# A change to a kernel

A Trainium2 kernel in raw Bass for eight cores. Each change is traced through the code before it is run; then its result is given, and at the end why.

## The inputs

From the reference program:

~~~python
kernel_name = 'mk_conv_preact_d1_conv_nchw192_9b1ea6'
_drawn_inputs = setup_inputs
def setup_inputs(seed: int = 0):
    np.random.seed(seed)
    _w = jnp.asarray
    def _rec_inputs():
        import jax
        import jax.numpy as jnp
        _gk = jax.random.key(seed)
        x = -0.0002221 + 1 * jax.random.normal(jax.random.fold_in(_gk, 1), (2, 192, 256, 256), jnp.float32)
        return x
    x = _rec_inputs()
    def _L0_conv_setup():
        import jax, jax.numpy as jnp
        import numpy as np
        DIM = 192
        HEADS = 8
        EPS = 1e-12
        def _l2norm(t):
            n = jnp.sqrt(jnp.sum(t * t, axis=-1, keepdims=True))
            return t / jnp.maximum(n, EPS)
        key = jax.random.key(seed)
        k1, k2, k3, k4 = jax.random.split(key, 4)
        b, c, h, w = (2, DIM, 256, 256)
        x = jax.random.normal(k1, (b, c, h, w), dtype=jnp.float32)
        qkv_w = jax.random.normal(k2, (3 * c, c), dtype=jnp.float32) * (1.0 / np.sqrt(c))
        dw_w = jax.random.normal(k3, (3 * c, 1, 3, 3), dtype=jnp.float32) * (1.0 / 3.0)
        proj_w = jax.random.normal(k4, (c, c), dtype=jnp.float32) * (1.0 / np.sqrt(c))
        temperature = jnp.ones((HEADS, 1, 1), dtype=jnp.float32)
        return {'x': x, 'qkv_w': qkv_w, 'dw_w': dw_w, 'proj_w': proj_w, 'temperature': temperature}
    _L0_conv_all = _L0_conv_setup()
    _L0_conv_in = {k: v for k, v in _L0_conv_all.items() if k in ('qkv_w', 'dw_w', 'proj_w', 'temperature', )}
    del _L0_conv_all
    return {
        "x": x,
        "L0_conv_qkv_w": _L0_conv_in["qkv_w"],
        "L0_conv_dw_w": _L0_conv_in["dw_w"],
        "L0_conv_proj_w": _L0_conv_in["proj_w"],
        "L0_conv_temperature": _L0_conv_in["temperature"],
    }
def setup_inputs(seed=0):
    import zlib
    import numpy as np
    out = dict(_drawn_inputs(seed))
    spreads = {'L0_conv_temperature': (1.0, 0.2)}
    factors = {}
    for name, (base, spread) in spreads.items():
        noise = np.random.default_rng([zlib.crc32(name.encode()), seed]).standard_normal(out[name].shape)
        drawn = base * np.exp(spread * noise) if base else spread * noise
        out[name] = jnp.asarray(drawn.astype(out[name].dtype))
    for name, factor in factors.items():
        out[name] = (out[name] * factor).astype(out[name].dtype)
    return out
~~~

## The kernel

This version passes the check below. Parts that the changes do not touch are left out, as marked.

~~~python
from contextlib import ExitStack
import numpy as np
from concourse import mybir
ALU = mybir.AluOpType
ACT = mybir.ActivationFunctionType
F32 = mybir.dt.float32
AX_X = mybir.AxisListType.X
CORES = 8
P = 128
BATCH, C, H, W = 2, 192, 256, 256
HEADS, HC = 8, 24
CHUNKS = 8
ROWS1 = H // CHUNKS
ROW_GROUPS, CHUNK_GROUPS = 2, 2
ROWS2 = ROWS1 // ROW_GROUPS
OWN = CHUNKS // CHUNK_GROUPS
REST = C - P
SETS1, SETS2 = ROWS1 + 2, ROWS2 + 2
PAD = W + 2
LQ, LK = HC * OWN, HC * CHUNKS
GROUP = 32
MAIN_HEADS = P // GROUP
EXTRA = GROUP - HC
OUT_COLS = W + W // 2
LATE_HEADS = [6, 7, 4, 5]
HALF_HEADS = {"rest": [6, 7, 6, 7], "extra": [4, 5, 4, 5]}
GROUPS = 32
GN_EPS, NORM_EPS = 1e-5, 1e-12
BN = 512
# ... lines 30 to 35 left out
GN_RING = 4
BANK = 512
DMA = 16
TAPS = [(dy, dx) for dy in range(3) for dx in range(3)]
LAST = len(TAPS) - 1
CHUNK_HALVES, ROW_PAIRS = "own chunks, others", "even rows, odd rows"
TILES = {"k0": (8, C, None), "q0": (4, 0, None), "k_rest": (4, C + P, CHUNK_HALVES), "q_rest": (4, P, ROW_PAIRS),
         "v0": (8, 2 * C, None), "v_rest": (4, 2 * C + P, CHUNK_HALVES)}
NAMES = list(TILES)
SLOTS = {name: n for name, (n, _, _) in TILES.items()}
STAGE1, STAGE2 = NAMES[:4], NAMES[4:]
FIRST_SLOT = {name: sum(SLOTS[m] for m in NAMES[:i]) for i, name in enumerate(NAMES)}
ALL_SLOTS = sum(SLOTS.values())
QK_SLOTS = sum(SLOTS[m] for m in STAGE1)
# ... lines 50 to 62 stand in the diff
        tiles = STAGE2 if g >= SETS1 else ["q_rest"] + DVE_TILES if g % 2 else DVE_TILES
        return [(g, m, j) for m in tiles for j in range(SLOTS[m] // 2)]
    first1 = fills(0) + fills(1) + fills(2)
    steps1 = [fills(r + 3) for r in range(ROWS1)]
    steps1[-1] += fills(SETS1 + 1) + fills(SETS1 + 2)
    steps2 = [fills(SETS1 + r + 3) if r + 3 < SETS2 else [] for r in range(ROWS2 + 1)]
# ... lines 69 to 73 left out
def small_fill_schedule():
    order = []
# ... lines 76 to 86 left out
def late_schedule():
    order = [("attn", 0, j) for j in range(4)]
# ... lines 89 to 99 left out
def conv_preact_core(nc, x_img, x_k, x_v, x_own, w_qkv_t, taps_in, proj_in, temperature, ident_in, group_avg_in, group_sel_in,
# ... lines 101 to 110 left out
    def first_set(tile):
        return 0 if tile in STAGE1 else SETS1
    k_norms = nc.dram_tensor("k_norms", [C, CHUNKS], F32).ap()
    q_norms = nc.dram_tensor("q_norms", [C, OWN], F32).ap()
    with ExitStack() as ctx:
        nc.disable_value_cache = True
        ctx.enter_context(nc.allow_non_contiguous_dma("norms of a few KB are permuted"))
        def sb(name, shape, dt=F32):
            return ctx.enter_context(nc.sbuf_tensor(name, shape, dt))
        def sem(name):
            return ctx.enter_context(nc.semaphore(name))
# ... lines 122 to 129 stand in the diff
        gn_scale, gn_shift = sb("gn_scale", [P, 2]), sb("gn_shift", [P, 2])
        u_bias = sb("u_bias", [P, len(TILES)])
        edge_bias = sb("edge_bias", [P, 2, ALL_SLOTS])
        pair_diag = sb("pair_diag", [P, 2, 3, P])
        sq_part = sb("sq_part", [P, QK_SLOTS, ROWS1])
        sumsq = sb("sumsq", [P, QK_SLOTS])
        odd_sumsq = sb("odd_sumsq", [REST, SLOTS["q_rest"]])
        nrm = sb("nrm", [P, 4, QK_SLOTS])
        row_scale = sb("row_scale", [LQ, HEADS])
        soft = sb("soft", [LQ, 4, HEADS])
# ... lines 140 to 170 stand in the diff
        bn = qk_mem[:, 0:GN_PER_PARTITION * W // BN * 6].rearrange("p (k s) -> p k s", s=6)
        k_scale = u_mem[0:LQ, u_start["q_rest"]:u_start["q_rest"] + HEADS * LK].rearrange("p (h n) -> p h n", h=HEADS)
        at = u_mem[:, u_start["q_rest"]:u_start["q_rest"] + 2 * CHUNKS * P].rearrange("p (s n) -> p s n", n=P)
        at_main = at[:, 0:CHUNKS]
        at_half = {"rest": at[:, CHUNKS:CHUNKS + OWN], "extra": at[:, CHUNKS + OWN:]}
        attended = [qk_mem[:, n * HEADS * W:(n + 1) * HEADS * W].rearrange("p (b w) -> p b w", b=4) for n in range(2)]
        proj = u_mem[:, u_start["k_rest"]:u_start["k_rest"] + HEADS * C].rearrange("p (h o) -> p h o", h=HEADS)
        v_extra = [u_mem[:, a:a + OWN * W].rearrange("p (s w) -> p s w", w=W)
                   for a in (u_start["k_rest"] + HEADS * C, u_start["k_rest"] + HEADS * C + OWN * W)]
        psum = ctx.enter_context(nc.psum_tensor("psum", [P, 8, BANK], F32))
        def small_bank(f):
            return psum[:, 2 + small_index[f] % 2, :]
        def late_bank(f):
            return psum[:, 2 + late_index[f] % LATE_BANKS, :]
        consts_loaded, late_consts_loaded = sem("consts_loaded"), sem("late_consts_loaded")
        gn_loaded = [sem(f"gn_loaded{q}") for q in range(GN_RING)]
        gn_read, gn_step, gn_dve = sem("gn_read"), sem("gn_step"), sem("gn_dve")
        gn_pe, gn_act = sem("gn_pe"), sem("gn_act")
# ... lines 189 to 197 stand in the diff
        scores_done = sem("scores_done")
        sums_ready, roots_ready, norms_ready, norm_step = sem("sums_ready"), sem("roots_ready"), sem("norms_ready"), sem("norm_step")
        norms_stored, scales_loaded = sem("norms_stored"), sem("scales_loaded")
        logits_ready, max_ready, exps_ready, soft_step, attn_ready = (sem("logits_ready"), sem("max_ready"), sem("exps_ready"),
                                                                     sem("soft_step"), sem("attn_ready"))
        proj_loaded, at_zeroed, attn_transposed = sem("proj_loaded"), sem("at_zeroed"), sem("attn_transposed")
        extra_copied = [sem("extra_copied0"), sem("extra_copied1")]
        half_attended, attended_made, projected, late_evac = (sem("half_attended"), sem("attended_made"), sem("projected"),
                                                              sem("late_evac"))
# ... lines 207 to 217 stand in the diff
            x_gn = x_img.rearrange("c h w -> (c h) w").rearrange("(p r) w -> p r w", p=P)
            def gn_load(k):
                r, n = GN_PARTS[k]
                sp.dma_start(gn_in[k % GN_RING][:, 0:n * W], x_gn[:, r:r + n, :]).then_inc(gn_loaded[k % GN_RING], DMA)
            def load_set(g):
                if g >= 2:
                    sp.wait_ge(u_ready, set_count(g - 2))
                source, t = (x_k, g) if g < SETS1 else (x_v, g - SETS1)
                sp.dma_start(x_ring[:, g % 2, :, :], source[:, t, :, :]).then_inc(x_loaded[g % 2], DMA)
            for k in range(GN_RING):
                gn_load(k)
            for k in range(GN_RING, len(GN_PARTS)):
                sp.wait_ge(gn_read, k - GN_RING + 1)
                gn_load(k)
            for tile, source in ((group_avg[:, :], group_avg_in), (group_sel[:, :, :], group_sel_in),
                                 (w_main[:, :], w_qkv_t[0:P, :]), (w_rest[0:REST, :], w_qkv_t[P:C, :]),
                                 (w_rest[REST:P, :], w_qkv_t[P:C, :]), (edge_mask[:, :, :], edge_mask_in)):
                sp.dma_start(tile, source).then_inc(consts_loaded, DMA)
            load_set(0)
            load_set(1)
            for tile, source in ((taps[:, :, :], taps_in), (ident[:, :], ident_in),
                                 (temp[:, :], temperature.partition_broadcast(LQ))):
                sp.dma_start(tile, source).then_inc(late_consts_loaded, DMA)
            def copy_input(r):
                sp.dma_start(out[:, r], x_own[:, r]).then_inc(input_copied, DMA)
            for g in range(2, SETS1 + 4):
                load_set(g)
                if g % 2 and 5 <= g < 5 + 2 * ROWS2:
                    copy_input((g - 5) // 2)
            def load_proj():
                sp.wait_ge(taps_done["k_rest"], tap_count("k_rest", ROWS1 - 1, LAST))
# ... lines 249 to 255 stand in the diff
                    sp.wait_ge(attended_made, 4 * (r - 1))
                sp.wait_ge(taps_done["v0"], tap_count("v0", r, LAST))
                copy_extra(r, "v0", [((GROUP * j + HC, OWN * half), REST * half + (EXTRA * j if j < 3 else GROUP))
                                     for half in range(2) for j in range(4)])
                sp.wait_ge(taps_done["v_rest"], tap_count("v_rest", r, LAST))
                copy_extra(r, "v_rest", [((REST * half + GROUP * j + HC, 0), REST * half + GROUP + EXTRA * (j + 1))
                                         for half in range(2) for j in range(2)])
            def store_norms():
                sp.wait_ge(norms_ready, 1)
                inv = nrm[:, 3]
                at = FIRST_SLOT
                sp.dma_start(k_norms[0:P, :], inv[:, at["k0"]:at["k0"] + CHUNKS]).then_inc(norms_stored, DMA)
                for half in range(2):
                    sp.dma_start(k_norms[P:C, OWN * half:OWN * (half + 1)],
                                 inv[REST * half:REST * (half + 1), at["k_rest"]:at["k_rest"] + CHUNKS // 2]).then_inc(norms_stored, DMA)
                sp.dma_start(q_norms[0:P, :], inv[:, at["q0"]:at["q0"] + OWN]).then_inc(norms_stored, DMA)
                sp.dma_start(q_norms[P:C, :], inv[0:REST, at["q_rest"]:at["q_rest"] + OWN]).then_inc(norms_stored, DMA)
                sp.wait_ge(norms_stored, 5 * DMA)
                sp.dma_start(row_scale[:, :], q_norms.rearrange("(h c) s -> (c s) h", h=HEADS)).then_inc(scales_loaded, DMA)
                sp.wait_ge(small_ready, small_index["row_pair", ROWS1 - 2, 1] + 1)
                sp.dma_start(u_mem[0:LQ, u_start["q_rest"]:u_start["q_rest"] + HEADS * LK],
                             k_norms.rearrange("(o c) s -> o (c s)", o=1).partition_broadcast(LQ)).then_inc(scales_loaded, DMA)
            load_proj()
            for r in range(ROWS2 + 1):
                if r:
                    gather_extra(r - 1)
                if r + 4 < SETS2:
                    load_set(SETS1 + r + 4)
                if r == 1:
                    store_norms()
            for q in range(2):
# ... lines 287 to 311 stand in the diff
                    pool.memset(logits_mem[0:LQ, HEADS * LK:], 0.0).then_inc(at_zeroed, 1)
                for n in attended_in(r):
                    add_out(n)
        @block.tensor
        def _(pe):
            pe.wait_ge(consts_loaded, CONSTS * DMA)
            pe.wait_ge(gn_dve, 1)
            pe.matmul(psum[:, 0, 0:2], group_avg[:, :], gn[:, 0:2], start=True, stop=True).then_inc(gn_pe, 1)
            pe.wait_ge(gn_dve, 2)
            pe.matmul(psum[:, 1, 0:2], group_sel[:, 0, :], gn[:, 4:6], start=True, stop=True)
            pe.matmul(psum[:, 1, 2:4], group_sel[:, 1, :], gn[:, 4:6], start=True, stop=True).then_inc(gn_pe, 1)
            pe.wait_ge(gn_dve, 4)
            pe.wait_ge(weights_scaled, 2)
            def biases(tiles, bank, at=0):
                for i, m in enumerate(tiles, at):
                    n, col, halves = TILES[m]
                    rows, parts = (REST, 2) if halves else (P, 1)
                    for half in range(parts):
                        bias = bank[rows * half:rows * (half + 1), i:i + 1]
                        pe.matmul(bias, w_main[:, col:col + rows], gn_shift[:, 0:1], start=True, stop=False)
                        mm = pe.matmul(bias, w_rest[0:REST, col:col + rows], gn_shift[0:REST, 1:2], start=False, stop=True)
# ... lines 333 to 335 left out
            def first_conv(fills):
                for pair in (fills[n:n + 2] for n in range(0, len(fills), 2)):
                    last = []
# ... lines 339 to 365 left out
            def convolve_row_pair(r, j):
# ... lines 367 to 369 left out
                pe.wait_ge(u_evac, u_count(r + 3, "q_rest"))
                free_small(f)
                for n in range(6):
                    ahead, dx = n // 3, n % 3
                    mm = pe.matmul(small_bank(f), pair_diag[:, ahead, dx, :],
                                   u["q_rest"][:, (r // 2 + ahead) % U_RING["q_rest"], 2 * j:2 * j + 2, dx:dx + W], start=n == 0, stop=n == 5)
                mm.then_inc(small_ready, 1)
            def convolved(m, r):
                if m in DVE_TILES:
                    pe.wait_ge(taps_done[m], tap_count(m, r, LAST))
                if m == "q_rest":
                    pe.wait_ge(small_evac, small_index["row_pair", r, 1] + 1)
            def to_pixels(m, r, fills):
                for j in fills:
                    f = (m, r, j)
                    if j == 0:
                        convolved(m, r)
                    free_small(f)
                    for a in range(4):
                        if m == "k0":
# ... lines 390 to 396 stand in the diff
                for h in range(HEADS):
                    heads = slice(HC * h, HC * (h + 1))
                    for half in range(2):
                        mm = pe.matmul(psum[0:LQ, 4 + h // 2, LK * (h % 2):LK * (h % 2 + 1)],
                                       q_t[:, r % 2, half, heads, :].rearrange("p c s -> p (c s)"),
                                       k_t[:, half, heads, :].rearrange("p c s -> p (c s)"),
                                       start=r == 0 and half == 0 and h % 2 == 0, stop=r == ROWS1 - 1 and half == 1,
                                       skip_group_check=True)
                mm.then_inc(scores_done, 1)
# ... lines 406 to 424 left out
            for r in range(ROWS1):
# ... lines 426 to 431 left out
                if r == 2:
                    free_small(("bias", 0, 0))
                    biases(STAGE2, small_bank(("bias", 0, 0))).then_inc(small_ready, 1)
# ... lines 435 to 437 left out
            def transpose_attn():
# ... lines 439 to 441 left out
                for j in range(4):
                    bank = late_bank(("attn", 0, j))
                    for i in range(OWN):
                        for g in range(4):
                            if j < 2:
                                h, s = g, OWN * j + i
                            else:
                                h, s = HALF_HEADS["rest" if j == 2 else "extra"][g], OWN * (g // 2) + i
                            mm = pe.matmul(bank[GROUP * g:GROUP * (g + 1), LQ * i:LQ * (i + 1)], by_slot[:, s, HC * h:HC * h + GROUP],
                                           ident[0:LQ, 0:LQ], start=True, stop=True)
# ... lines 452 to 458 stand in the diff
                for s in range(CHUNKS):
                    for j in range(4):
                        f, rows = ("attended", n, j), slice(GROUP * j, GROUP * j + HC)
                        if s == 0:
# ... lines 463 to 469 stand in the diff
                else:
                    pe.wait_ge(half_attended, 4 * (n + 1))
                for s in range(OWN):
                    for j in range(4):
                        part = "rest" if (j < 2) == (phase == 0) else "extra"
                        to = j if phase == 0 else (j + 2) % 4
                        rows = slice(GROUP * j, GROUP * j + HC)
                        mm = pe.matmul(late_bank(("attended", n, to))[:, W:2 * W], at_half[part][rows, s, :], data[part][rows, s, :],
                                       start=phase == 0 and s == 0, stop=phase == 1 and s == OWN - 1)
                        if s == OWN - 1:
                            mm.then_inc(attended_made if phase else half_attended, 1)
            def project(n):
                if n == 0:
                    pe.wait_ge(proj_loaded, DMA)
                order = [(h, j, half) for j in range(4) for half, h in enumerate((j, LATE_HEADS[j]))]
                for i, (h, j, half) in enumerate(order):
                    if half == 0:
                        pe.wait_ge(late_evac, late_index["attended", n, j] + 1)
                    for s in range(OWN):
                        f, rows = ("projected", n, s), slice(GROUP * s, GROUP * s + HC)
                        if i == 0:
                            free_late(f)
                        mm = pe.matmul(late_bank(f)[:, 0:W], proj[rows, h, 0:P], attended[n % 2][rows, j, W * half:W * (half + 1)],
# ... lines 493 to 495 left out
                for i, (h, j, half) in enumerate(order):
                    for s in range(OWN):
                        f, rows = ("projected", n, s), slice(GROUP * s, GROUP * s + HC)
# ... lines 499 to 522 left out
        def _(act):
            def take_u(fills):
                for g, m, j in fills:
                    if g == SETS1 and j == 0:
                        act.wait_ge(bias_ready, 5)
                    if g == 0 and m == STAGE1[1] and j == 0:
                        act.wait_ge(bias_ready, 4)
                    f, t = u_index[g, m, j], g - first_set(m)
                    place = g % 4 if m != "q_rest" else g // 2 % 2
                    if j == 0 and g >= 4:
                        before = g - 4
# ... lines 534 to 543 stand in the diff
                    bank = psum[:, f % 2, :].rearrange("p (s w) -> p s w", s=2)
                    first = 1 if m == "q_rest" else 0
                    if t in (first, (SETS1 if m in STAGE1 else SETS2) - 1):
                        edge = 0 if t == first else 1
                        for s in range(2):
                            slot = FIRST_SLOT[m] + s0 + 2 * s
                            ins = act.activation(rows[:, s], bank[:, s], ACT.Identity, bias=edge_bias[:, edge, slot:slot + 1])
                    else:
                        i = NAMES.index(m)
                        ins = act.activation(rows, bank, ACT.Identity, bias=u_bias[:, i:i + 1])
                    ins.then_inc(u_evac, 1)
            def take_pixels(m, r, fills):
                for j in fills:
                    f = (m, r, j)
                    if m == "k0" and j == 0 and r:
                        act.wait_ge(scores_done, r)
                    if m == "k0":
                        to = k_t[:, j // 2, 0:P, 4 * (j % 2):4 * (j % 2 + 1)]
                    elif m == "k_rest":
                        to = k_t[:, j, P:C, :].rearrange("p c (e s) -> p c e s", e=2)
                    elif m == "q0":
                        to = q_t[:, r % 2, j, 0:P, :]
                    else:
                        to = q_t[:, :, j, P:C, :]
# ... lines 568 to 574 left out
                    act.activation(to, bank, ACT.Identity).then_inc(small_evac, 1)
            def take_row_pair(r, j):
                if j == 0 and r >= 2:
                    used(act, "q_rest", r - 2)
                f = ("row_pair", r, j)
                act.wait_ge(small_ready, small_index[f] + 1)
                act.activation(conv["q_rest"][0][:, 2 * j:2 * j + 2, :], small_bank(f).rearrange("p (s w) -> p s w", s=2),
                               ACT.Identity).then_inc(small_evac, 1)
            def square(m, r):
                if m in DVE_TILES:
# ... lines 585 to 634 stand in the diff
            act.wait_ge(pads_zeroed, 1)
            act.wait_ge(late_consts_loaded, LATE_CONSTS * DMA)
            n = u_count(1, DVE_TILES[-1])
            take_u(first_fills1[:n])
            begin_products(DVE_TILES, 1)
            taken, n = n, u_count(2, DVE_TILES[0])
            take_u(first_fills1[taken:n])
            end_products(DVE_TILES, 1)
            take_u(first_fills1[n:])
            def take_step(r, fills):
                groups = fill_groups(r, fills)
                if r + 1 == ROWS1:
                    square("k0", r)
                    square("q0", r)
# ... lines 649 to 675 stand in the diff
                if r % 2 == 0:
                    take_row_pair(r, 1)
                square("k_rest", r)
                if r % 2 == 0:
                    take_pixels("q_rest", r, (0, 1))
                    square("q_rest", r)
            for r in range(ROWS1):
# ... lines 683 to 690 left out
                if r == 2:
                    act.wait_ge(small_ready, small_index["bias", 0, 0] + 1)
                    act.activation(u_bias[:, len(STAGE1):], small_bank(("bias", 0, 0))[:, 0:len(STAGE2)], ACT.Identity).then_inc(small_evac, 1)
                    act.wait_ge(small_evac, small_index["bias", 0, 0] + 1)
                    for m in STAGE2:
                        i, slots = NAMES.index(m), slice(FIRST_SLOT[m], FIRST_SLOT[m] + SLOTS[m])
                        ins = act.activation(edge_bias[:, :, slots], edge_mask[:, :, slots], ACT.Identity, scale=u_bias[:, i:i + 1])
                    ins.then_inc(bias_ready, 1)
            def take_attn():
                act.wait_ge(at_zeroed, 2)
                for j in range(4):
                    act.wait_ge(attn_transposed, 4 * (j + 1))
                    act.activation(at[:, OWN * j:OWN * (j + 1), :].rearrange("p i (s c) -> p i s c", s=OWN)[:, :, :, 0:HC],
                                   late_bank(("attn", 0, j))[:, 0:OWN * LQ].rearrange("p (i c s) -> p i s c", i=OWN, s=OWN),
                                   ACT.Identity).then_inc(late_evac, 1)
            def take_attended(n):
                act.wait_ge(attended_made, 4 * (n + 1))
                if n >= 2:
                    act.wait_ge(projected, 12 * (n - 1))
                for j in range(4):
                    act.activation(attended[n % 2][:, j, :], late_bank(("attended", n, j)), ACT.Identity).then_inc(late_evac, 1)
# ... lines 712 to 720 stand in the diff
            def exps():
                act.wait_ge(max_ready, 1)
                for h in range(HEADS):
                    ins = act.activation(logits[:, h, :], logits[:, h, :], ACT.Exp, bias=soft[:, 1, h:h + 1],
                                         accum_out=soft[:, 2, h:h + 1])
                ins.then_inc(exps_ready, 1)
# ... lines 727 to 751 left out
        def _(dve):
# ... lines 753 to 787 left out
            dve.tensor_scalar(w_rest[:, :], w_rest[:, :], gn_scale[:, 1:2], None, ALU.mult).then_inc(weights_scaled, 1)
            for part, bank in ((slice(0, 1), 2), (slice(1, len(STAGE1)), 3)):
                dve.wait_ge(gn_pe, 3 + part.start)
                dve.tensor_copy(u_bias[:, part], psum[:, bank, part]).then_inc(bias_ready, 1)
                dve.wait_ge(bias_ready, 1 + 2 * part.start)
                for i, m in list(enumerate(STAGE1))[part]:
                    slots = slice(FIRST_SLOT[m], FIRST_SLOT[m] + SLOTS[m])
                    ins = dve.tensor_scalar(edge_bias[:, :, slots], edge_mask[:, :, slots], u_bias[:, i:i + 1], None, ALU.mult)
                ins.then_inc(bias_ready, 1)
            dve.wait_ge(late_consts_loaded, LATE_CONSTS * DMA)
            i = NAMES.index("q_rest")
            for ahead in range(2):
                for dx in range(3):
                    k = TAPS.index((2 * ahead, dx))
                    ins = dve.tensor_scalar(pair_diag[:, ahead, dx, :], ident[:, :], taps[:, i, k:k + 1], None, ALU.mult)
            ins.then_inc(diag_made, 1)
            dve.wait_ge(diag_made, 1)
            for ahead in range(2):
                for dx in range(3):
                    k, a, b = TAPS.index((1, dx)), slice(REST, P), slice(0, REST)
                    rows, cols = (a, b) if ahead == 0 else (b, a)
                    ins = dve.tensor_scalar(pair_diag[rows, ahead, dx, cols], ident[rows, rows], taps[rows, i, k:k + 1], None, ALU.mult)
# ... lines 810 to 853 stand in the diff
                small(dve.tensor_copy(odd_sumsq[:, :], sumsq[REST:P, a:]), norm_step, 2)
                dve.tensor_tensor(sumsq[0:REST, a:], sumsq[0:REST, a:], odd_sumsq[:, :], ALU.add).then_inc(sums_ready, 1)
            def norms():
                dve.wait_ge(roots_ready, 1)
                small(dve.tensor_scalar(nrm[:, 1], nrm[:, 0], NORM_EPS, None, ALU.max), norm_step, 3)
                small(dve.reciprocal(nrm[:, 2], nrm[:, 1]), norm_step, 4)
# ... lines 860 to 863 left out
            def make_logits():
                dve.wait_ge(scores_done, ROWS1)
                dve.wait_ge(scales_loaded, 2 * DMA)
                small(dve.tensor_tensor(row_scale[:, :], row_scale[:, :], temp[:, :], ALU.mult), soft_step, 1)
                for h in range(HEADS):
                    ins = dve.scalar_tensor_tensor(logits[:, h, :], psum[0:LQ, 4 + h // 2, LK * (h % 2):LK * (h % 2 + 1)],
                                                   row_scale[:, h:h + 1], k_scale[:, h, :], ALU.mult, ALU.mult)
                small(ins, logits_ready, 1)
                small(dve.tensor_reduce(soft[:, 0], logits[:, :, :], AX_X, ALU.max), soft_step, 2)
                dve.tensor_scalar(soft[:, 1], soft[:, 0], -1.0, None, ALU.mult).then_inc(max_ready, 1)
            def divide():
                dve.wait_ge(exps_ready, 1)
                small(dve.reciprocal(soft[:, 3], soft[:, 2]), soft_step, 3)
                dve.tensor_tensor(logits[:, :, :], logits[:, :, :],
# ... lines 878 to 886 stand in the diff
                        later[r, k]()
def chunk_order(group):
    own = list(range(OWN * group, OWN * (group + 1)))
    return own + [s for s in range(CHUNKS) if s not in own]
def v_channels():
    main = [list(range(HC * h, HC * (h + 1))) for h in range(HEADS)]
    extra = main[4] + main[5]
    parts = [main[h] + extra[EXTRA * n:EXTRA * (n + 1)] for n, h in enumerate((0, 1, 2, 3, 6, 7))]
    return np.array(sum(parts, []))
def edge_masks(order, row_group):
    mask = np.ones((P, 2, ALL_SLOTS), np.float32)
    for m in NAMES:
        first, last = (True, True) if m in STAGE1 else (row_group == 0, row_group == ROW_GROUPS - 1)
        for half in range(2):
            for s in range(SLOTS[m]):
                chunk = order[OWN * half + s] if TILES[m][2] == CHUNK_HALVES else order[s]
                rows, slot = slice(REST * half, REST * (half + 1)), FIRST_SLOT[m] + s
# ... lines 904 to 909 left out
def kernel(x, L0_conv_qkv_w, L0_conv_dw_w, L0_conv_proj_w, L0_conv_temperature):
# ... lines 911 to 913 left out
    group_avg = np.where(p[:, None] // 4 == p[None, :] // 4, 0.25, 0.0).astype(np.float32)
    channel = np.stack([p, P + p % REST])
    group_sel = np.where(p[:, None, None] // 4 == channel[None] // (C // GROUPS), 0.25, 0.0).astype(np.float32)
# ... lines 917 to 935 left out
        rows = np.stack(chunks, axis=2)
        rest = np.concatenate([rows[P:, :, 0::2], rows[P:, :, 1::2]])
# ... lines 938 to 968 left out
~~~

## The check

Each version is built for the chip and then run in the instruction-level simulator with its race detector on. The run must end, and the outputs must be finite and agree with the reference within bounds. A version can fail by a data race, a semaphore race, a deadlock, NaN or inf, wrong values, a read of memory that it has not written, or a refusal by the build. The simulator fills memory that was never written with NaN and refuses most reads of bytes that still belong to an earlier tile.

## Change 1, to the kernel above

~~~diff
--- before.py
+++ after.py
@@ -50,13 +50,15 @@
 USED_BY = {"k0": "v0", "q0": "v_rest"}
 RING_OF = {v: k for k, v in USED_BY.items()} | {m: m for m in STAGE1}
 DVE_TILES = ["k0", "q0", "k_rest"]
-FIRST_ON_DVE = 2
-def on_dve(m, r):
-    return 0 if m in DVE_TILES and r == 0 else FIRST_ON_DVE
+PRODUCTS = {m: 3 if m in DVE_TILES else 2 for m in DVE_TILES + STAGE2}
+def products(m, r):
+    return 0 if m in DVE_TILES and r == 0 else PRODUCTS[m]
 def tap_count(m, r, k):
-    return sum(len(TAPS) - on_dve(m, n) for n in range(r)) + k - on_dve(m, r) + 1
-def made(m, r):
-    return r if m in DVE_TILES else r + 1
+    return sum(len(TAPS) - products(m, n) for n in range(r)) + k - products(m, r) + 1
+def made(m, r, n):
+    return sum(products(m, i) for i in range(r)) + n + 1
+def added(m, r, n):
+    return sum(products(m, i) - 1 for i in range(r) if products(m, i)) + n
 U_RING = {"k0": 4, "q0": 4, "k_rest": 4, "q_rest": 2}
 def u_schedule():
     def fills(g):
@@ -122,8 +124,6 @@
         w_main, w_rest = sb("w_main", [P, 3 * C]), sb("w_rest", [P, 3 * C])
         taps = sb("taps", [P, len(TILES), 9])
         ident = sb("ident", [P, P])
-        group_avg = sb("group_avg", [P, P])
-        group_sel = sb("group_sel", [P, 2, P])
         temp = sb("temp", [LQ, HEADS])
         edge_mask = sb("edge_mask", [P, 2, ALL_SLOTS])
         gn = sb("gn", [P, 16])
@@ -140,31 +140,31 @@
         x_ring = sb("x_ring", [P, 2, X_SLOTS, W])
         u_mem = sb("u_mem", [P, sum(U_RING[m] * SLOTS[m] for m in STAGE1) * PAD])
         conv_mem = sb("conv_mem", [P, 36, W])
+        group_avg = conv_mem[:, 34, 0:P]
+        group_sel = conv_mem[:, 35, :].rearrange("p (k m) -> p k m", k=2)
         qk_mem = sb("qk_mem", [P, 2 * C * (CHUNKS + 2 * OWN)])
         logits_mem = sb("logits_mem", [P, HEADS * LK + EXTRA * CHUNKS])
         logits = logits_mem[0:LQ, 0:HEADS * LK].rearrange("p (h n) -> p h n", h=HEADS)
-        junk = [sb(f"junk{n}", [P, OWN, W]) for n in range(2)]
+        junk = sb("junk", [P, OWN, W])
         result = sb("result", [P, 2, OWN, OUT_COLS])
-        second_mem = sb("second_mem", [P, 8, W])
+        product_mem = sb("product_mem", [P, 16, W])
         u_start = {m: PAD * sum(U_RING[n] * SLOTS[n] for n in STAGE1[:i]) for i, m in enumerate(STAGE1)}
         u = {m: u_mem[:, u_start[o]:u_start[o] + U_RING[o] * SLOTS[m] * PAD].rearrange("p (q s w) -> p q s w", q=U_RING[o], w=PAD)
              for m, o in RING_OF.items()}
         def two(first, n):
             return [conv_mem[:, first:first + n], conv_mem[:, first + n:first + 2 * n]]
-        conv = {"k0": two(0, 8), "q0": two(16, 4), "k_rest": two(24, 4), "q_rest": [conv_mem[:, 32:36]] * 2,
-                "v0": two(0, 8) + [conv_mem[:, 24:32]], "v_rest": two(16, 4) + [junk[0][:, :, :]]}
         result_slots = result[:, :, :, :].rearrange("p q s w -> p (q s w)").rearrange("p (s w) -> p s w", w=W)
-        first_k_rest = logits_mem[:, 0:4 * W].rearrange("p (s w) -> p s w", w=W)
-        first_mem = {"k0": result_slots[:, 0:8], "q0": result_slots[:, 8:12], "k_rest": first_k_rest,
-                     "v0": qk_mem[:, 2 * HEADS * W:].rearrange("p (s w) -> p s w", s=8), "v_rest": conv_mem[:, 32:36]}
-        second_mem_of = {"k0": second_mem[:, :, :], "q0": second_mem[:, 0:4], "k_rest": second_mem[:, 4:8],
-                         "v0": second_mem[:, :, :], "v_rest": second_mem[:, 0:4]}
-        def second(m, r):
-            if m == "v_rest" and r >= 2:
-                return junk[1][:, :, :]
-            return second_mem_of[m]
-        def first(m, r):
-            return first_mem[RING_OF[m] if r < 2 else m]
+        conv = {"k0": two(0, 8) + [result_slots[:, 0:8]], "q0": two(16, 4) + [result_slots[:, 8:12]],
+                "k_rest": two(24, 4) + [logits_mem[:, 0:4 * W].rearrange("p (s w) -> p s w", w=W)],
+                "q_rest": [conv_mem[:, 32:36]] * 3,
+                "v0": two(0, 8) + [conv_mem[:, 24:32], qk_mem[:, 2 * HEADS * W:].rearrange("p (s w) -> p s w", s=8)],
+                "v_rest": two(16, 4) + [conv_mem[:, 32:36], junk[:, :, :]]}
+        product_of = {"k0": product_mem[:, 0:8], "q0": product_mem[:, 8:12], "k_rest": product_mem[:, 12:16],
+                      "v0": product_mem[:, 0:8], "v_rest": product_mem[:, 8:12]}
+        def conv_of(m, r):
+            if m in STAGE1:
+                return conv[m][r % 3]
+            return conv[m][(r - 1) % 4] if r else conv[RING_OF[m]][(ROWS1 + r) % 3]
         k_t = qk_mem[:, 0:2 * C * CHUNKS].rearrange("p (x c s) -> p x c s", x=2, s=CHUNKS)
         q_t = qk_mem[:, 2 * C * CHUNKS:].rearrange("p (q x c s) -> p q x c s", q=2, x=2, s=OWN)
         gn_in = [u_mem[:, GN_CHUNK * q:GN_CHUNK * (q + 1)] for q in range(GN_RING)]
@@ -189,9 +189,8 @@
         weights_scaled, bias_ready, pads_zeroed, diag_made = sem("weights_scaled"), sem("bias_ready"), sem("pads_zeroed"), sem("diag_made")
         x_loaded = [sem("x_loaded0"), sem("x_loaded1")]
         u_ready, u_evac = sem("u_ready"), sem("u_evac")
-        first_made = {m: sem(f"first_made_{m}") for m in first_mem}
-        second_made = {m: sem(f"second_made_{m}") for m in first_mem}
-        second_added = {m: sem(f"second_added_{m}") for m in first_mem}
+        product_made = {m: sem(f"product_made_{m}") for m in PRODUCTS}
+        product_added = {m: sem(f"product_added_{m}") for m in PRODUCTS}
         taps_done = {m: sem(f"taps_done_{m}") for m in NAMES}
         small_ready, small_evac = sem("small_ready"), sem("small_evac")
         squared = sem("squared")
@@ -207,11 +206,11 @@
         input_copied = sem("input_copied")
         out_stored = [sem("out_stored0"), sem("out_stored1")]
         CONSTS, LATE_CONSTS, EXTRA_COPIES = 6, 3, 12
-        squares = [(m, r) for r in range(ROWS1) for m in STAGE1 if m != "q_rest" or r % 2 == 0]
+        squares = [(m, r, part) for r in range(ROWS1) for m in STAGE1 if m != "q_rest" or r % 2 == 0 for part in range(SLOTS[m] // 4)]
         squared_at = {square: n + 1 for n, square in enumerate(squares)}
         def used(engine, m, r):
             engine.wait_ge(small_ready, small_index[m, r, SLOTS[m] // 2 - 1 if m != "q_rest" else 1] + 1)
-            engine.wait_ge(squared, squared_at[m, r])
+            engine.wait_ge(squared, squared_at[m, r, SLOTS[m] // 4 - 1])
         block = ctx.enter_context(nc.Block())
         @block.sync
         def _(sp):
@@ -249,7 +248,7 @@
                 sp.dma_start(proj, proj_in).then_inc(proj_loaded, DMA)
             def copy_extra(r, tile, sources):
                 for rows, to in sources:
-                    sp.dma_start(v_extra[r % 2][to:to + EXTRA], conv[tile][r % 3][rows[0]:rows[0] + EXTRA, rows[1]:rows[1] + OWN]).then_inc(
+                    sp.dma_start(v_extra[r % 2][to:to + EXTRA], conv_of(tile, r)[rows[0]:rows[0] + EXTRA, rows[1]:rows[1] + OWN]).then_inc(
                         extra_copied[r % 2], DMA)
             def gather_extra(r):
                 if r >= 2:
@@ -287,25 +286,26 @@
                 sp.wait_ge(out_stored[q], DMA * ROWS2 // 2)
         @block.gpsimd
         def _(pool):
-            def add_second(m, r):
-                pool.wait_ge(first_made[m], made(m, r))
-                pool.wait_ge(second_made[m], made(m, r))
-                pool.dma_start(first(m, r), second(m, r), accum_op=ALU.add).then_inc(second_added[m], DMA)
+            def add_product(m, r, n):
+                pool.wait_ge(product_made[m], made(m, r, n))
+                pool.dma_start(conv_of(m, r), product_of[m], accum_op=ALU.add).then_inc(product_added[m], DMA)
+            def add_products(tiles, r):
+                for n in range(1, max(PRODUCTS[m] for m in tiles)):
+                    for m in tiles:
+                        if n < PRODUCTS[m]:
+                            add_product(m, r, n)
             def add_out(r):
                 pool.wait_ge(late_evac, late_index["projected", r, 3] + 1)
                 if r == 0:
                     pool.wait_ge(input_copied, DMA * ROWS2)
                 pool.dma_start(out[:, r], result[:, r % 2], accum_op=ALU.add).then_inc(out_stored[r % 2], DMA)
             for r in range(1, ROWS1):
-                for m in DVE_TILES:
-                    add_second(m, r)
+                add_products(DVE_TILES, r)
             for r in range(2):
-                for m in STAGE2:
-                    add_second(m, r)
+                add_products(STAGE2, r)
             for r in range(ROWS2 + 1):
                 if r + 2 < ROWS2:
-                    for m in STAGE2:
-                        add_second(m, r + 2)
+                    add_products(STAGE2, r + 2)
                 if r == 1:
                     pool.wait_ge(logits_ready, 1)
                     pool.memset(at, 0.0).then_inc(at_zeroed, 1)
@@ -390,7 +390,7 @@
                             s, half = 4 * (j % 2) + a, j // 2
                         else:
                             s, half = a, j
-                        mm = pe.transpose(small_bank(f)[:, P * a:P * (a + 1)], conv[m][r % 2][:, s, P * half:P * (half + 1)], ident[:, :])
+                        mm = pe.transpose(small_bank(f)[:, P * a:P * (a + 1)], conv_of(m, r)[:, s, P * half:P * (half + 1)], ident[:, :])
                     mm.then_inc(small_ready, 1)
             def make_scores(r):
                 pe.wait_ge(small_evac, max(small_index["k_rest", r, 1], small_index["q_rest", r - r % 2, 1]) + 1)
@@ -452,7 +452,7 @@
                             if i == OWN - 1:
                                 mm.then_inc(attn_transposed, 1)
             def attend_main(n):
-                v0 = conv["v0"][n % 3]
+                v0 = conv_of("v0", n)
                 pe.wait_ge(taps_done["v0"], tap_count("v0", n, LAST))
                 if n == 0:
                     pe.wait_ge(late_evac, 4)
@@ -463,7 +463,7 @@
                             free_late(f)
                         pe.matmul(late_bank(f)[:, 0:W], at_main[rows, s, :], v0[rows, s, :], start=s == 0, stop=s == CHUNKS - 1)
             def attend_half(n, phase):
-                data = {"rest": conv["v_rest"][n % 3], "extra": v_extra[n % 2]}
+                data = {"rest": conv_of("v_rest", n), "extra": v_extra[n % 2]}
                 if phase == 0:
                     pe.wait_ge(taps_done["v_rest"], tap_count("v_rest", n, LAST))
                     pe.wait_ge(extra_copied[n % 2], EXTRA_COPIES * DMA * (n // 2 + 1))
@@ -534,10 +534,14 @@
                         if m == "q_rest":
                             act.wait_ge(small_ready, small_index["row_pair", before - 1, 1] + 1)
                         else:
-                            tile, step, k = (RING_OF[m], before, 2) if before < SETS1 else (m, before - SETS1, 2)
-                            if before < SETS1 and before >= ROWS1:
-                                step, k = ROWS1 - 1, 5 if before == ROWS1 else LAST
-                            act.wait_ge(taps_done[tile], tap_count(tile, step, k))
+                            tile, row, rows = (RING_OF[m], before, ROWS1) if before < SETS1 else (m, before - SETS1, ROWS2)
+                            if row >= rows:
+                                act.wait_ge(taps_done[tile], tap_count(tile, rows - 1, 5 if row == rows else LAST))
+                            else:
+                                if products(tile, row):
+                                    act.wait_ge(product_made[tile], made(tile, row, products(tile, row) - 1))
+                                row, k = (row - 1, 5) if products(tile, row) == 3 else (row, 2)
+                                act.wait_ge(taps_done[tile], tap_count(tile, row, k))
                     act.wait_ge(u_ready, f + 1)
                     s0 = 4 * (j // 2) + j % 2
                     rows = u[m][:, place, s0:s0 + 3:2, 1:W + 1]
@@ -585,50 +589,48 @@
                     act.wait_ge(taps_done[m], tap_count(m, r, LAST))
                 if m == "q_rest":
                     act.wait_ge(small_evac, small_index["row_pair", r, 1] + 1)
-                n = squared_at[m, r] - 1
-                if n:
-                    act.wait_ge(squared, n)
                 at = r // 2 if m == "q_rest" else r
                 for s in range(SLOTS[m]):
+                    n = squared_at[m, r, s // 4] - 1
+                    if s % 4 == 0 and n:
+                        act.wait_ge(squared, n)
                     slot = FIRST_SLOT[m] + s
-                    ins = act.activation(junk[s // 4][:, s % 4, :], conv[m][r % 2][:, s, :], ACT.Square,
-                                         accum_out=sq_part[:, slot, at:at + 1])
-                ins.then_inc(squared, 1)
-            def first_tap(m, r):
+                    ins = act.activation(junk[:, s % 4, :], conv_of(m, r)[:, s, :], ACT.Square, accum_out=sq_part[:, slot, at:at + 1])
+                    if s % 4 == 3:
+                        ins.then_inc(squared, 1)
+            def free_conv(m, r):
+                if m in STAGE1:
+                    if r >= 3:
+                        used(act, m, r - 3)
+                elif r < 3:
+                    used(act, RING_OF[m], ROWS1 - 3 + r)
+                elif r == 3:
+                    used(act, *(("k_rest", ROWS1 - 1) if m == "v0" else ("q_rest", ROWS1 - 2)))
+                elif r == 4:
+                    act.wait_ge(scores_done, ROWS1)
+                    act.wait_ge(squared, len(squares))
+                else:
+                    act.wait_ge(attended_made, 4 * (r - 3))
+            def product(m, r, n):
                 g, i = first_set(m) + r, NAMES.index(m)
                 act.wait_ge(u_evac, u_count(g, m))
-                if m in STAGE2 and r == 2:
-                    act.wait_ge(scores_done, ROWS1)
-                    used(act, "q_rest", ROWS1 - 2)
-                elif r > 1 or m in STAGE2:
-                    tile, step = (m, r - 1) if r else (RING_OF[m], ROWS1 - 1)
-                    act.wait_ge(taps_done[tile], tap_count(tile, step, FIRST_ON_DVE))
-                act.activation(first(m, r), u[m][:, g % 4, :, 0:W], ACT.Identity, scale=taps[:, i, 0:1]).then_inc(first_made[m], 1)
-            def second_tap(m, r):
-                g, i = first_set(m) + r, NAMES.index(m)
-                if m == "k0":
-                    before = [("q0", r), ("k_rest", r)]
-                elif m in ("q0", "k_rest"):
-                    before = [("k0", r + 1)]
-                elif m == "v0":
-                    before = [("v_rest" if r <= 2 else "v0", r)] if r else [("q0", ROWS1), ("k_rest", ROWS1)]
+                if n == 0:
+                    free_conv(m, r)
+                    to = conv_of(m, r)
                 else:
-                    before = [("v0", r + 1)] if r < 2 else [("v_rest", r)]
-                    if r == 2:
-                        act.wait_ge(squared, len(squares))
-                for tile, steps in before:
-                    steps = made(tile, steps - 1)
-                    if steps > 0:
-                        act.wait_ge(second_added[tile], DMA * steps)
-                act.activation(second(m, r), u[m][:, g % 4, :, 1:1 + W], ACT.Identity, scale=taps[:, i, 1:2]).then_inc(second_made[m], 1)
+                    tile, row, last = (m, r, n) if m in STAGE1 or added(m, r, n) > 1 else (RING_OF[m], ROWS1 - 1, PRODUCTS[RING_OF[m]])
+                    if added(tile, row, last) > 1:
+                        act.wait_ge(product_added[tile], DMA * (added(tile, row, last) - 1))
+                    to = product_of[m]
+                act.activation(to, u[m][:, g % 4, :, n:n + W], ACT.Identity, scale=taps[:, i, n:n + 1]).then_inc(product_made[m], 1)
             def begin_products(tiles, r):
                 for m in tiles:
-                    first_tap(m, r)
-                    if m == tiles[0]:
-                        second_tap(m, r)
+                    product(m, r, 0)
+                    product(m, r, 1)
             def end_products(tiles, r):
-                for m in tiles[1:]:
-                    second_tap(m, r)
+                for m in tiles:
+                    for n in range(2, PRODUCTS[m]):
+                        product(m, r, n)
             act.wait_ge(gn_dve, 3)
             act.activation(gn[:, 8:10], gn[:, 6:8], ACT.Sqrt).then_inc(gn_act, 1)
             act.wait_ge(bias_ready, 2)
@@ -649,27 +651,27 @@
                 take_u(groups[0])
                 take_pixels("k0", r, (0, 1))
                 if r + 2 < ROWS1:
-                    end_products(DVE_TILES, r + 2)
+                    end_products(DVE_TILES[:1], r + 2)
                 take_u(groups[1])
                 take_pixels("k0", r, (2, 3))
                 if r + 2 == ROWS1:
-                    first_tap("v0", 0)
-                elif r + 1 == ROWS1:
-                    end_products(STAGE2, 1)
+                    product("v0", 0, 0)
+                elif r + 2 < ROWS1:
+                    end_products(DVE_TILES[1:], r + 2)
                 take_u(groups[2])
                 if r + 2 == ROWS1:
-                    second_tap("v0", 0)
+                    product("v0", 0, 1)
                 take_pixels("q0", r, (0, 1))
                 if r + 1 < ROWS1:
                     square("k0", r)
                 if r + 2 == ROWS1:
-                    first_tap("v_rest", 0)
+                    product("v_rest", 0, 0)
                 take_u(groups[3])
                 take_pixels("k_rest", r, (0, 1))
                 if r + 1 < ROWS1:
                     square("q0", r)
                 if r + 2 == ROWS1:
-                    end_products(STAGE2, 0)
+                    product("v_rest", 0, 1)
                 take_u(groups[4])
                 if r + 2 == ROWS1:
                     begin_products(STAGE2, 1)
@@ -712,9 +714,6 @@
             def take_out(n):
                 if n >= 2:
                     act.wait_ge(out_stored[n % 2], DMA * (n // 2))
-                else:
-                    for m in STAGE2:
-                        act.wait_ge(taps_done[m], tap_count(m, 1, FIRST_ON_DVE))
                 act.wait_ge(projected, 12 * (n + 1))
                 for s in range(OWN):
                     act.activation(result[:, n % 2, s, :], late_bank(("projected", n, s))[:, 0:OUT_COLS], ACT.Identity).then_inc(late_evac, 1)
@@ -810,44 +809,35 @@
             ins.then_inc(diag_made, 1)
             def tap(m, r, k):
                 g, (dy, dx) = first_set(m) + r, TAPS[k]
-                acc = before = conv[m][r % len(conv[m])]
-                if k == on_dve(m, r):
+                acc = conv_of(m, r)
+                if k == products(m, r):
                     if k:
-                        before = first(m, r)
-                        dve.wait_ge(second_added[m], DMA * made(m, r))
-                    if m in STAGE2 and r >= 3:
-                        dve.wait_ge(attended_made, 4 * (r - 2))
-                    elif m in STAGE2 and r == 2:
-                        used(dve, "k_rest", ROWS1 - 1)
-                        dve.wait_ge(squared, len(squares))
-                    elif m in STAGE2:
-                        used(dve, RING_OF[m], ROWS1 - 2 + r)
-                    elif r >= 2:
-                        used(dve, m, r - 2)
+                        dve.wait_ge(product_added[m], DMA * added(m, r, k - 1))
                 else:
                     dve.wait_ge(taps_done[m], tap_count(m, r, k - 1))
-                if dx == 0 and (dy == 2 or r == 0) or (k == on_dve(m, r) and r == 0):
+                if dx == 0 and (dy == 2 or r == 0) or (k == products(m, r) and r == 0):
                     dve.wait_ge(u_evac, u_count(g + dy, m))
                 i = NAMES.index(m)
                 if k == 0:
                     dve.tensor_scalar(acc, u[m][:, (g + dy) % 4, :, dx:dx + W], taps[:, i, k:k + 1], None, ALU.mult).then_inc(
                         taps_done[m], 1)
                     return
-                dve.scalar_tensor_tensor(acc, u[m][:, (g + dy) % 4, :, dx:dx + W], taps[:, i, k:k + 1], before, ALU.mult,
+                dve.scalar_tensor_tensor(acc, u[m][:, (g + dy) % 4, :, dx:dx + W], taps[:, i, k:k + 1], acc, ALU.mult,
                                          ALU.add).then_inc(taps_done[m], 1)
             for dy in range(3):
                 for m in DVE_TILES:
                     for dx in range(3):
                         tap(m, 0, 3 * dy + dx)
             for r in range(1, ROWS1):
-                for k in range(FIRST_ON_DVE, len(TAPS)):
+                for k in range(len(TAPS)):
                     for m in DVE_TILES:
-                        tap(m, r, k)
+                        if k >= products(m, r):
+                            tap(m, r, k)
             def small(ins, semaphore, n):
                 ins.then_inc(semaphore, 1)
                 dve.wait_ge(semaphore, n)
             def sum_squares():
-                dve.wait_ge(squared, len(DVE_TILES) * ROWS1 + ROWS1 // 2)
+                dve.wait_ge(squared, len(squares))
                 a = FIRST_SLOT["q_rest"]
                 dve.tensor_reduce(sumsq[:, 0:a], sq_part[:, 0:a, :], AX_X, ALU.add)
                 small(dve.tensor_reduce(sumsq[:, a:], sq_part[:, a:, 0:ROWS1 // 2], AX_X, ALU.add), norm_step, 1)
@@ -878,9 +868,9 @@
                                   soft[:, 3].rearrange("p (h o) -> p h o", o=1).to_broadcast([LQ, HEADS, LK]), ALU.mult).then_inc(attn_ready, 1)
             later = {(1, 2): sum_squares, (1, 3): norms, (1, LAST): make_logits, (2, 4): divide}
             for r in range(ROWS2):
-                order = [(m, k) for k in range(FIRST_ON_DVE, len(TAPS)) for m in STAGE2]
+                order = [(m, k) for k in range(len(TAPS)) for m in STAGE2 if k >= products(m, r)]
                 if r == ROWS2 - 1:
-                    order = [(m, k) for m in STAGE2 for k in range(FIRST_ON_DVE, len(TAPS))]
+                    order = [(m, k) for m in STAGE2 for k in range(products(m, r), len(TAPS))]
                 for m, k in order:
                     tap(m, r, k)
                     if m == STAGE2[-1] and (r, k) in later:
~~~

### Trace

1. The diff, hunk by hunk.
   - `PRODUCTS`, `products`, `made`, `added` replace `FIRST_ON_DVE`. Stage-1 tiles get 3 ACT products per row and stage-2 tiles 2.
   - `group_avg` and `group_sel` move into `conv_mem` slots 34 and 35. `junk` is halved, and `second_mem` (8 slots) becomes `product_mem` (16).
   - `conv` gets three stage-1 slots and four stage-2 slots, chosen by `conv_of`.
   - The semaphores become `product_made` and `product_added`.
   - `squares` gains parts. Pool `add_product` accumulates straight into `conv_of`.
   - PE and SP reads go through `conv_of`. The `take_u` waits change.
   - `square`, `free_conv` and `product` change on ACT. `take_step` is rearranged and `take_out` loses a wait.
   - DVE taps start at `products(m, r)`, in place.

2. Space. In bytes per partition:
   - u_mem is 72·258·4 = 74304, conv 36864, qk 24576, logits 6400, junk 4096, result 12288, product 16384.
   - `X_SLOTS` is on a line left out. Eight main chunks plus four packed ones suggest 12, so x_ring is 24576.
   - Weights take 4608, pair_diag 3072, sq_part 2560, and the small tiles about 2050.
   - The sum is about 211.7 thousand. The Trainium skill gives about 208 KiB = 212992 usable (SBUF page), which leaves about 1.3 KB. Moving the group matrices (1536 bytes) is what makes it fit, though the total rests on that slot count.

3. Group matrices. Slots 34 and 35 are otherwise written by `take_row_pair` (`q_rest`) and by v_rest rows 3, 7, 11 and 15. Does a row pair overwrite them before PE reads them? ACT waits for `small_ready` from a PE matmul issued after the group matmuls, and PE matmuls complete in order. `conv_mem[:, 35, :]` has 256 columns, so k=2, m=128 holds. Closed.

4. Counts, k0.
   - Row 0 has 0 products. Row 1: `made(1,1)` = 2, `made(1,2)` = 3; `added(1,1)` = 1, `added(1,2)` = 2.
   - Product n=2 of row 1 waits for 16·(2−1) = 16, so the n=1 DMA has landed before ACT rewrites `product_mem`. DVE's first tap, k=3, waits for `added(1,2)`·16 = 32.
   - Row 31: `added(31,2)` = 62, and 31 rows × 2 adds = 62.
   - Stage 2 row 0, n=1: `added` = 1 selects `("k0", 31, 3)`, 63−1 = 62. All k0 adds are finished before v0 takes slots 0:8. The same holds for q0 and v_rest.

5. Could two accumulating DMAs meet on one `conv_of` buffer? The Trainium skill warns that an accumulate's read and write are not held together. The n=2 DMA waits for `product_made` at 3, and ACT makes that product only after `product_added` shows n=1 landed. One add is in flight per tile, so partial increments cannot mix either. The n=0 product precedes through `made(...)= n+1`. Ordered.

6. Does the Pool order stall? For row 1 it runs n=1 for k0, q0, k_rest, then n=2. ACT's `begin_products` makes n=0 and 1 for all three before any n=2. Of Pool's adds, the n=2 k0 product waits only on the n=1 k0 add, already fed. At a middle row 16, the n=1 product waits for row 15's n=2 add, whose product ACT issued a step earlier. No cycle.

7. Stage-1 conv reuse. `free_conv(m, r)` for r≥3 waits on `used(act, m, r-3)`, the pixel transposes plus squares. The DVE write follows by ACT product → Pool DMA → `product_added`. The line calling `begin_products` for later rows is left out. `end_products(DVE_TILES[:1], r + 2)` in step r places it at or before that, needing row r−1, whose squares end step r−1. Rows 1 and 2 need no wait: `result` and `logits_mem` have no earlier user printed.

8. Hand-over. 31%3 = 1, 30%3 = 0, 29%3 = 2.
   - Stage-2 row 0 takes slot 2 and waits for row 29; row 1 takes `conv_mem` 0:8 (slot 0) and waits for row 30; row 2 takes slot 1 and waits for row 31. All match `ROWS1 - 3 + r`.
   - Row 3 v0 takes 24:32, both k_rest slots in `conv_mem`, after `("k_rest", 31)`. v_rest takes 32:36 after `("q_rest", 30)`.
   - Row 4 v0 takes qk_mem 4096:6144 after `scores_done` 32. v_rest takes `junk` after all squares.
   - Row r≥5 reuses row r−4, whose attend ends at 4·(r−3). PE waits for `extra_copied` inside that attend, so the SP copy's read is covered too.

9. Is the new ACT wait on `attended_made` a deadlock? ACT waits for 8 at row 5. The replaced `first_tap` waited for tap 2 of row 4, which DVE made only after `attended_made` 4·(4−2) = 8. The new wait asks nothing beyond that old chain, so it brings no new cycle.

10. `take_u` overwrites set g−4. For g=5, row 1 has three products: ACT waits for `made(1,2)` = 3 and `tap_count(0,5)` = 6, the last DVE read of set 1. For g=4, row 0 has none, so tap 2 applies, count 3. For g=34, before=30: products of row 30 and taps of row 29 through k=5. before=32 keeps k=5 of row 31, and 33 keeps `LAST`. Stage 2 waits for both products and tap 2. No reader is missed.

11. DVE first reads: with r≥1 and k=3, dy=1 reads set r+1, awaited at dy=2 of row r−1. For stage 2 r=0, k=2 and then dy=1 dx=0 both wait on `u_evac`. Product n=2 reads columns 2:258 of a 258 row, pads zeroed.

12. Squares: 32·4 + 16 = 144 entries. k0 contributes two parts, and each group of four waits for the previous count before reusing `junk`. The list order k0, q0, k_rest, q_rest matches ACT's. `sum_squares` waits for `len(squares)`.

13. Does the wait dropped from `take_out` matter? Row 0 of v0 and v_rest now lives in `result` slots 0:12. `take_out(0)` waits for `projected` 12, after attend 0 and its copies; row 29 of k0 and q0 ended before v0 began. `make_logits` overwrites k_rest slot 2 after all squares and `scores_done` 32. Both close.

14. `begin_products(STAGE2, 1)` in step 30 needs row 30's k0 and q0 squares, done just above it, and the row-0 adds, whose products stand above. `end_products` for stage 2 becomes an empty range.

15. The riskiest new access is the repeated accumulate into `conv_of`, closed by `act.wait_ge(product_added[tile], DMA * (added(tile, row, last) - 1))`. What remains is the tight space sum and the omitted loop lines. No printed line leads to a failure, so a pass is forecast.

Verdict before the run: it passes the check (chance of passing: 85 in 100).

### Result

The version passed the check. It also gave the right result on a Trainium2 chip.

## Why change 1 passed

A near version failed with a data race:

~~~text
RaceCondition: Single-core race (core 0)
READ(sq_part) without proper synchronization with prior op WRITE(sq_part) which is Activation instruction #1504, but this READ is only synchronized with Activation instructions through #1502.
Prior Instruction I-11097 : ACT Activation wait:S[squared]>=138 out=[dt.float32@junk_set:[[1024, 128], [1, 256]], dt.float32@sq_part_set+414:[[640, 128], [1, 1]]] in=[dt.float32@conv_mem_set+6144:[[9216, 128], [1, 256]], 0, 1, 0] func=ActivationFunctionType.Square 
[cut]
~~~

From that version to this one:

~~~diff
--- before.py
+++ after.py
@@ -838,5 +838,5 @@
                 dve.wait_ge(semaphore, n)
             def sum_squares():
-                dve.wait_ge(squared, len(DVE_TILES) * ROWS1 + ROWS1 // 2)
+                dve.wait_ge(squared, len(squares))
                 a = FIRST_SLOT["q_rest"]
                 dve.tensor_reduce(sumsq[:, 0:a], sq_part[:, 0:a, :], AX_X, ALU.add)
~~~

`squared` used to rise once per tile and row, and `len(DVE_TILES) * ROWS1 + ROWS1 // 2` = 96 + 16 = 112 was the full total. Now `junk` holds four slots, so `square` increments after every four, and `for part in range(SLOTS[m] // 4)` gives k0 two entries per row: 64 + 32 + 32 + 16 = 144. `dve.wait_ge(squared, len(squares))` follows that total.

The near version keeps 112 and differs only in this line. Its message names a Square that waits for `squared` 138 and writes `sq_part_set+414`: 12·32 + 30, the first k_rest slot at row 30. Rows 0 to 29 give 135 entries; k0 and q0 of row 30 bring 138, so the write belongs to entry 139, which a wait for 112 does not cover. The reader is a `tensor_reduce` in `sum_squares`. Its ordering through #1502 likely comes from the last row-1 v_rest product, reached through `product_made`, `product_added` and the tap before `sum_squares`.

The rule, from the code and the message: a read of what another engine's compute wrote is ordered only behind what the waits before it on its engine reach, and a wait on a count below the total does not by itself reach the increments past that count. The other main risk, repeated accumulation into `conv_of`, is held by the `product_added` wait in `product`, as the Trainium skill's DMA page requires.

The trace in hindsight. The forecast was right. No step that the verdict rests on is false; step 1 is loose, since `q_rest` is not in `PRODUCTS` and row 0 of the stage-1 tiles gets no products. Step 12 decided it: 144 entries recounts as 32·4 + 16, and it tied `sum_squares` to `len(squares)`, the very line of the near version. Steps 4 and 5 closed the accumulate hazard, with 62 adds before the hand-over. Step 2 guessed 12 for `X_SLOTS`, and step 7 rested on the left-out line that calls `begin_products`; the pass and the chip run settle that the buffers fit and that this placement neither hangs nor races.

To carry over. When a change splits one semaphore increment into several per row, recount the total and check every wait that uses a hand-written total, above all a final reduction that reads all the results.
